# Gated cross-attention and quantised feed-forward block with residual adds

A Trainium2 kernel in raw Bass, and a series of changes to it. Each change is traced through the code, then its result is given.

The Pool, scalar, vector and tensor engines each walk the same slot loop, `for s in range(-AHEAD, LAST)`, and `events(s)` names the extra work of a slot; one slot handles a pair of heads of one batch entry. The tensor engine writes scores into turns of `ps_max` (three buffers) and `ps_exp` (two buffers of 1024 columns), the vector engine takes row maxima, the scalar engine turns scores into `probs`, and `attend` accumulates `probs` against `v_aug` in `ps_pv`. The scalar engine copies `ps_pv` to `pv_sb`, the "att" and "back" turns normalise the result and add it to `x_sb`, and a second layer norm feeds a feed-forward layer with quantised weights and activations. Counting semaphores order everything: `vec_full`/`vec_out` and `exp_full` with its release counts for bank turns, `exp_done`, `pv_done` and `pv_copied` for the attention buffers.

## The inputs

The reference program's inputs, by name, type and shape:

~~~text
x: float32 [8, 128, 256]
ctx_2048: float32 [8, 128, 256]
mask_Bx1x2048_fk1: float32 [8, 1, 256]
g_xattn: float32 [1]
g_ffn: float32 [1]
L0_xattn_Wq: float32 [128, 128]
L0_xattn_bq: float32 [128]
L0_xattn_Wk: float32 [128, 128]
L0_xattn_bk: float32 [128]
L0_xattn_Wv: float32 [128, 128]
L0_xattn_bv: float32 [128]
L0_ffn_W1: float32 [1024, 256]
L0_ffn_W2: float32 [256, 1024]
~~~

## The kernel

This version passes the check below. Parts that the changes do not touch are left out, as marked.

~~~python
from contextlib import ExitStack
import concourse.bass as bass
from concourse import mybir
F32 = mybir.dt.float32
BF16 = mybir.dt.bfloat16
F16 = mybir.dt.float16
ALU = mybir.AluOpType
ACT = mybir.ActivationFunctionType
AX_X = mybir.AxisListType.X
HD = 8
NEG = 1000000.0
EPS = 1e-5
ROUND = 1536.0
def gated_block(nc, x, ctx_in, mask, g_xattn, g_ffn, Wq, bq, Wk, bk, Wv, bv, W1, W2, out):
    B, C, T = x.shape
    H = C // HD
    FF = W1.shape[0]
    PAIRS = B // 2
    HP = H // 2
    SLOTS = B * HP
    QUADS = SLOTS // 2
    AHEAD = 7
    QH = H // 4
    MASK_ROW = HD
    SHIFT_ROW = HD + 1
    NEG_FIRST = NEG * HD ** 0.5
    FC = FF // 128
    DC = T // 128
    PROBS = 4
    VEC = 3
    WN = FF * T
    VH = 32
    V_LEN = 2 * DC * H * VH
    O_COLS = (HP + 1) * HD
    with ExitStack() as ctx:
        def sb(name, shape, dt):
            return ctx.enter_context(nc.sbuf_tensor(name, shape, dt))
        def psum(name, shape, dt):
            return ctx.enter_context(nc.psum_tensor(name, shape, dt))
        def sem(name):
            return ctx.enter_context(nc.semaphore(name))
# ... lines 42 to 98 left out
        y = sb("y", [128, T], F32)
        yq = sb("yq", [128, T], F16)
        yT = sb("yT", [128, T], BF16)
        ys = sb("ys", [128, B, 4], F32)
        hb = sb("hb", [128, FF], F32)
        hs = sb("hs", [128, B, 6], F32)
        hq = sb("hq", [128, FF], F16)
        hT = sb("hT", [128, FF], BF16)
        names = """ld_x0 ld_xe ld_x1 ld_x_rest ld_mask0 ld_mask1 ld_mask_rest ld_ce ld_mrow ld_mflat ld_wq ld_wk ld_wv ld_bias ld_bias_std ld_bv ld_gates ld_w1 ld_w2
            consts rows_clear rows_set k_mask mrow_ready wT_ready wk_T wq_T std_T v_T bias_full bias_ready bias_std mask_ready tg_ready
            ln_stats rstd_ready xn_first xn_ready first_ready first_set first_bias first_mask qk_ready v_ready v_clear
            vec_full vec_out amax_out mix_out exp_full exp_done
            shift_in pv_done pv_copied
            ln2_stats y_ready y_max y_scale yq_ready tanh_done up_out h_max h_scale hq_ready stored
            w_sum w_scaled w_rounded w_quant w_copied dve pool""".split()
        S = {n: sem(n) for n in names}
        ld_c = [sem(f"ctx_in{p}") for p in range(PAIRS)]
        qk_rows = [sem(f"qk_rows_in{p}") for p in range(PAIRS)]
        fixed_rows = [sem(f"fixed_rows_in{p}") for p in range(PAIRS)]
        PAIR_EVENTS = {"fixed": -10, "stats": -10, "xn": -9, "k": -8, "rows_k": -7, "q": -6, "rows_q": -5}
        FIRST_EVENTS = {"first2": -7, "k": -6, "q": -6, "first3": -5, "rows_k": -5, "rows_q": -5, "turn_v": -4, "copy_v": -4,
                        "mrow": -4, "load_w": -4, "v": -3, "clear": -2}
        V_AT = 3
        HALF_EVENTS = {"shift": 4 - AHEAD}
        ENTRY_EVENTS = {"att": 9, "back": 11, "y_max": 13, "y_quant": 13, "y_turn": 15, "upa": 16, "ha": 16, "ra": 17,
                        "upb": 18, "hb": 18, "rb": 19, "h_quant": 19, "h_turn": 21, "down": 23}
        W_EVENTS = {"w_sum0": 4, "w_sum1": 5, "w_sum2": 6, "w_sum3": 7, "w_total": 8, "w_round0": 9, "w_round1": 10,
                    "w_clip0": 11, "w_round2": 11, "w_round3": 12, "w_turn0": 13, "w_clip1": 13, "w_turn1": 15}
        LAST = HP * (B - 1) + 24
        def events(s):
            use = [(w, n) for n in range(2 * B) for w, at in HALF_EVENTS.items() if s == HP // 2 * n + at]
            use += [(w, 0) for w, at in FIRST_EVENTS.items() if s == at]
            use += [(w, p) for p in range(1, PAIRS) for w, at in PAIR_EVENTS.items() if s == 16 * p - AHEAD + at]
            use += [("v", p) for p in range(1, PAIRS) if s == 16 * p - V_AT]
            use += [(w[:-1], int(w[-1])) if w[-1] in "0123" else (w, 0) for w, at in W_EVENTS.items() if s == at]
            return use + [(w, b) for b in range(B) for w, at in ENTRY_EVENTS.items() if s == HP * b + at]
        def beside(g):
            return g % 2 == 1 and g < AHEAD
        MIX = ("q", "k", "shift", "y_turn", "h_turn")
# ... lines 138 to 152 left out
        FIRST_ORDER = [("k", 0), ("q", 0), ("k", 1), ("q", 1), ("k", 2), ("q", 2), ("k", 3), ("q", 3)]
        def first_bank(what, u):
            if u < 2:
                return {("k", 0): ps_pv[:], ("q", 0): ps_max[:, 2, :], ("k", 1): ps_exp[:, 1, 512:1024],
                        ("q", 1): ps_exp[:, 1, 0:512]}[what, u][:, 0:T]
            return ps_pv[:, 0:T] if what == "k" else ps_pv[:, T:2 * T]
# ... lines 159 to 161 left out
        def at_rows(rows, b, h):
            return rows[32 * (h % 4):32 * (h % 4) + 32, b // 2 % 2, h // 4, (b % 2) * T:(b % 2 + 1) * T]
        def columns(p):
            return slice(0 if p else T, 2 * T)
        @block.sync
        def _(sp):
            def load_x(b0, b1, done):
                sp.dma_start(x_sb[:, b0:b1, :], x[b0:b1].rearrange("b c t -> c b t")).then_inc(done, 16)
            def load_mask(b0, b1, done):
                sp.dma_start(mask_b[:, b0:b1, :].rearrange("p b t -> p (b t)"),
                             mask[b0:b1].rearrange("b o t -> o (b t)").to_broadcast([128, (b1 - b0) * T])).then_inc(done, 16)
            def load_ctx(p):
                sp.dma_start(c_sb[:, p, :].rearrange("c (b t) -> c b t", b=2),
                             ctx_in[2 * p:2 * p + 2].rearrange("b c t -> c b t")).then_inc(ld_c[p], 16)
            def fixed(p):
                if p < 2:
                    sp.wait_ge(S["rows_clear"], p + 1)
                else:
                    sp.wait_ge(S["exp_full"], exp_at[("exp", 2 * HP * (p - 1) - 1)] + 1)
# ... lines 181 to 189 left out
            def qk_to_rows(what, p):
                at, o = columns(p), "qk".index(what)
                rows = (q4, k4)[o]
                sp.wait_ge(S["qk_ready"], 2 * p + 2 - o)
                for j in range(4):
                    sp.dma_start(rows[32 * j:32 * j + HD, p % 2, :, at], qk[32 * j:32 * j + 32, o, at]).then_inc(qk_rows[p], 16)
# ... lines 196 to 231 left out
        def _(pool):
            n = [0]
            def link(ins):
                n[0] += 1
                ins.then_inc(S["pool"], 1)
                pool.wait_ge(S["pool"], n[0])
            def identity(eye):
                link(nc.gpsimd.memset(eye[:], 0.0))
                nc.gpsimd.affine_select(out=eye[:], in_=eye[:], compare_op=ALU.not_equal, fill=1.0, base=0,
                                        pattern=[[-1, 128]], channel_multiplier=1).then_inc(S["consts"], 1)
# ... lines 242 to 250 left out
            def inverse_std(var, r, minus):
                link(nc.gpsimd.tensor_scalar(r, var, EPS, None, ALU.add))
                return nc.gpsimd.tensor_tensor(r, r, minus, ALU.pow)
            def entry_std(i):
                pool.wait_ge(S["ln_stats"], i + 1)
                inverse_std(mv[:, i, 1:2], rstd[:, i:i + 1], minus_half[:, 0:1]).then_inc(S["rstd_ready"], 1)
            def pair_std(p):
                pool.wait_ge(S["ln_stats"], p + 2)
                if p == 1:
                    pool.wait_ge(S["xn_first"], 2)
                if p >= 2:
                    pool.wait_ge(S["xn_ready"], p - 1)
                inverse_std(mv[:, :, 1], rstd[:], minus_half[:]).then_inc(S["rstd_ready"], 1)
            def mask_first(what, u):
                pool.wait_ge(S["first_bias"], FIRST_ORDER.index((what, u)) - 3)
                rows, m = (q4, mask_b[:, 0, :]) if what == "q" else (k4, k_mask0[:])
                nc.gpsimd.tensor_tensor(rows[:, 0, u, 0:T], rows[:, 0, u, 0:T], m, ALU.mult).then_inc(S["first_mask"], 1)
            def clear_rows(p):
                nc.gpsimd.memset(k4[:, p, :, columns(p)], 0.0)
                nc.gpsimd.memset(q4[:, p, :, columns(p)], 0.0).then_inc(S["rows_clear"], 1)
# ... lines 271 to 278 left out
            def clear_v(i):
                link(nc.gpsimd.memset(v_aug[:, i], 0.0))
                ins = nc.gpsimd.memset(v_aug[:, i, 16:16 + V_LEN].rearrange("s (n d) -> s n d", d=VH)[:, :, HD:HD + 1], 1.0)
                ins.then_inc(S["v_clear"], 1)
# ... lines 283 to 298 left out
            def pair_normalise(p):
                pool.wait_ge(S["rstd_ready"], p + 2)
                pool.wait_ge(S["exp_full"], exp_at[("q", p - 1)] + 1)
                for i in range(2):
                    ins = nc.gpsimd.tensor_scalar(xn[:, i * T:(i + 1) * T], x_sb[:, 2 * p + i, :], mv[:, i, 0:1],
                                                  rstd[:, i:i + 1], ALU.subtract, ALU.mult)
                ins.then_inc(S["xn_ready"], 1)
# ... lines 306 to 313 left out
            def normalise_y(b):
                pool.wait_ge(S["ln2_stats"], b + 1)
                link(inverse_std(mv2[:, 1:2], rstd2[:], minus_half[:, 0:1]))
                nc.gpsimd.tensor_scalar(y[:], x_sb[:, b, :], mv2[:, 0:1], rstd2[:], ALU.subtract, ALU.mult).then_inc(S["y_ready"], 1)
            def quant_scale(at, floor, per):
                link(nc.gpsimd.tensor_scalar(at[1], at[0], floor, per, ALU.max, ALU.mult))
                link(nc.gpsimd.tensor_tensor(at[2], at[1], minus_one[:], ALU.pow))
# ... lines 321 to 328 left out
            def quantise_h(b):
# ... lines 330 to 336 left out
                if b >= 1:
                    pool.wait_ge(S["exp_full"], exp_at[("h_turn", b - 1)] + 1)
                nc.gpsimd.tensor_scalar(hq[:], hb[:], at[3], ROUND, ALU.mult, ALU.add).then_inc(S["hq_ready"], 1)
                nc.gpsimd.tensor_scalar(at[4], at[1], gate_mean[:], None, ALU.mult).then_inc(S["h_scale"], 1)
            for s in range(-AHEAD, LAST):
                for what, i in events(s):
# ... lines 343 to 364 left out
        def _(act):
            def load_entry(b, done):
                act.dma_start(c_sb[:, b // 2, b % 2 * T:(b % 2 + 1) * T], ctx_in[b]).then_inc(done, 16)
            load_entry(0, ld_c[0])
            act.dma_start(wqkv[:, 0, :], Wq).then_inc(S["ld_wq"], 16)
            act.wait_ge(S["consts"], 1)
            for o, bvec in ((1, bk), (0, bq)):
                act.dma_start(brow[QH * (1 - o):QH * (2 - o), :].rearrange("u (j r) -> u j r", j=4)[:, :, 0:HD],
                              bvec.rearrange("(u j d) -> u j d", u=QH, d=HD)).then_inc(S["ld_bias"], 16)
            act.wait_ge(S["consts"], 2)
            nc.scalar.activation(tg[:], ident[:, 0:2], ACT.Tanh).then_inc(S["tg_ready"], 1)
            for o, bvec in ((1, bk), (0, bq)):
                act.dma_start(brow_std[1 - o:2 - o, :].rearrange("o (jd u) -> o jd u", u=QH),
                              bvec.rearrange("(o u jd) -> o jd u", o=1, u=QH), allow_slow_non_contiguous=True).then_inc(S["ld_bias_std"], 16)
            load_entry(1, S["ld_ce"])
            def turn_q():
                act.wait_ge(S["consts"], 3)
                act.wait_ge(S["wT_ready"], 2)
                src = turn_bank["q"][:, 0:128].rearrange("c (u j d) -> c u j d", u=QH, j=4)
                dst = wT4[:, 0, :, :].rearrange("c u (j r) -> c u j r", j=4)[:, :, :, 0:HD]
                nc.scalar.activation(dst, src, ACT.Copy, scale=HD ** -0.5).then_inc(S["wq_T"], 1)
            def std_weights():
                act.wait_ge(S["wk_T"], 1)
                act.wait_ge(S["wq_T"], 1)
                for o in (1, 0):
                    src = wT4[:, o, :, :].rearrange("c u (j r) -> c u j r", j=4)[:, :, :, 0:HD]
                    dst = wT[:, o, :].rearrange("c (j d u) -> c u j d", j=4, u=QH)
                    nc.scalar.activation(dst, src, ACT.Copy).then_inc(S["std_T"], 1)
            def std_biases():
                act.wait_ge(S["bias_full"], 2)
                for o in (1, 0):
                    ins = nc.scalar.activation(biases[:, 2 * QH + 1 - o:2 * QH + 2 - o], std_bank[:, 1 - o:2 - o], ACT.Copy,
                                               scale=1.0 if o else HD ** -0.5)
                ins.then_inc(S["bias_std"], 1)
            turn_q()
            act.wait_ge(S["ld_mask0"], 16)
            act.wait_ge(S["rows_set"], 1)
            nc.scalar.activation(k_mask0[:], mask_b[:, 0, :], ACT.Identity, bias=row_by[:, 1:2],
                                 scale=row_by[:, 0:1]).then_inc(S["k_mask"], 1)
            act.wait_ge(S["ld_mrow"], 16)
            nc.scalar.activation(mrow[:, T:2 * T], mrow[:, T:2 * T], ACT.Copy, bias=-NEG, scale=NEG).then_inc(S["mrow_ready"], 1)
            std_weights()
            std_biases()
            def evac_first(what, u):
                o = "qk".index(what)
                act.wait_ge(S["first_ready"], 2 * u + 2)
                nc.scalar.activation((k4 if o else q4)[:, 0, u, 0:T], first_bank(what, u), ACT.Identity,
                                     bias=biases[:, QH * (1 - o) + u:QH * (1 - o) + u + 1]).then_inc(S["first_bias"], 1)
            act.wait_ge(S["bias_ready"], 1)
            act.wait_ge(S["bias_std"], 1)
            def add_bias(what, p):
                o, n = "qk".index(what), exp_at[(what, p)]
                act.wait_ge(S["exp_full"], n + 1)
                if p:
                    act.wait_ge(qk_rows[p - 1], 16 * 8)
                at = columns(p)
                nc.scalar.activation(qk[:, o, at], ps_exp[:, n % 2, at], ACT.Identity,
                                     bias=biases[:, 2 * QH + 1 - o:2 * QH + 2 - o]).then_inc(S["mix_out"], 1)
            def sum_weights(i):
                act.wait_ge(S["ld_w2"] if i >= 2 else S["ld_w1"], 16)
                if i:
                    act.wait_ge(S["w_sum"], i)
                nc.scalar.activation(hb[:], w_nat[i // 2][:, i % 2 * FF:(i % 2 + 1) * FF], ACT.Abs,
                                     accum_out=wsum[:, i:i + 1]).then_inc(S["w_sum"], 1)
            def round_weights(i):
                act.wait_ge(S["w_scaled"], 1)
                at = slice(i % 2 * FF, (i % 2 + 1) * FF)
                nc.scalar.activation(w_q[i // 2][:, at], w_nat[i // 2][:, at], ACT.Copy, bias=ROUND,
                                     scale=wscale[:, i // 2:i // 2 + 1]).then_inc(S["w_rounded"], 1)
            def copy_weights(w):
                n = exp_at[("w_turn", w)]
                act.wait_ge(S["exp_full"], n + 1)
                for half in range(2):
# ... lines 438 to 441 left out
                    else:
                        dst = w2T[:, 4 * half:4 * half + 4, :]
                        src = src.rearrange("f (c d) -> f c d", c=4)
                    nc.scalar.activation(dst, src, ACT.Copy, bias=-ROUND).then_inc(S["w_copied"], 1)
            for s in range(-AHEAD, LAST):
                if 0 <= s < SLOTS:
                    act.wait_ge(S["exp_full"], exp_at[("exp", s)] + 1)
                    if s >= PROBS:
                        act.wait_ge(S["pv_done"], (s - PROBS) // 2 + 1)
                    nc.scalar.activation(probs[:, s % PROBS, :], ps_exp[:, exp_at[("exp", s)] % 2, :],
                                         ACT.Exp).then_inc(S["exp_done"], 1)
                if s >= 4 and s % 4 == 0 and s <= SLOTS:
                    q = (s - 2) // 2
                    act.wait_ge(S["pv_done"], q + 1)
                    if q // 4:
                        act.wait_ge(S["vec_full"], vec_at[("att", q // 4 - 1)] + 1)
                    nc.scalar.activation(pv_sb[:, q // 2 % 2, :], ps_pv[:, 0:T], ACT.Copy).then_inc(S["pv_copied"], 1)
                for what, i in events(s):
                    if what in ("first2", "first3"):
                        evac_first("k", int(what[-1]))
                        evac_first("q", int(what[-1]))
                    if what == "turn_v":
                        act.wait_ge(S["ld_gates"], 32)
                        act.wait_ge(S["tg_ready"], 1)
                        nc.scalar.activation(tg[:], gates[:], ACT.Tanh).then_inc(S["tg_ready"], 1)
                    if what == "mrow":
                        nc.scalar.activation(mrow[:, 2 * T:], mrow[:, 2 * T:], ACT.Copy, bias=-NEG,
                                             scale=NEG).then_inc(S["mrow_ready"], 1)
                    if what == "w_sum":
                        sum_weights(i)
# ... lines 472 to 481 left out
                    if what == "shift":
                        if i >= 1:
                            act.wait_ge(S["shift_in"], 16 * i)
                        nc.scalar.activation(negm[:], bank[0:HP, 0:T], ACT.Copy).then_inc(S["mix_out"], 1)
                        act.wait_ge(S["mix_out"], mix_at[("shift", i)] + 1)
                        b, u = i // 2, i % 2 * 2
                        act.dma_start(q4[SHIFT_ROW::32, b // 2 % 2, u:u + 2, (b % 2) * T:(b % 2 + 1) * T],
                                      negm[:]).then_inc(S["shift_in"], 16)
                    if what == "y_turn":
                        if i >= 1:
# ... lines 492 to 494 left out
                    if what in ("upa", "upb"):
# ... lines 496 to 498 left out
                        at = slice(0, 512) if what == "upa" else slice(512, 1024)
                        nc.scalar.activation(hb[:, at], bank[:, 0:512], ACT.Tanh, scale=ys[:, i, 3:4]).then_inc(S["tanh_done"], 1)
                    if what == "h_turn":
                        if i >= 1:
                            act.wait_ge(S["vec_full"], vec_at[("down", i - 1)] + 1)
                        nc.scalar.activation(hT[:], bank[:, 0:512].bitcast(F16), ACT.Copy, bias=-ROUND).then_inc(S["mix_out"], 1)
        @block.vector
        def _(dve):
            n = [0]
            def link(ins):
                n[0] += 1
                ins.then_inc(S["dve"], 1)
                dve.wait_ge(S["dve"], n[0])
            def entry_stats(i):
                dve.wait_ge(S["ld_xe"] if i else S["ld_x0"], 16)
                link(nc.vector.bn_stats(stats[:, i, :], x_sb[:, i, :]))
                nc.vector.bn_aggr(mv[:, i, :], stats[:, i, :]).then_inc(S["ln_stats"], 1)
            def pair_stats(p):
                dve.wait_ge(S["ld_x_rest"] if p >= 2 else S["ld_x1"], 16)
                if p >= 2:
                    dve.wait_ge(S["xn_ready"], p - 1)
# ... lines 520 to 522 left out
                nc.vector.bn_aggr(mv[:, 1, :], stats[:, 1, :]).then_inc(S["ln_stats"], 1)
            dve.wait_ge(S["consts"], 2)
            nc.vector.tensor_reduce(row_mask[:], ident[:, MASK_ROW::32], AX_X, ALU.add)
            link(nc.vector.tensor_reduce(row_shift[:], ident[:, SHIFT_ROW::32], AX_X, ALU.add))
            link(nc.vector.tensor_scalar(row_by[:, 0:1], row_mask[:], NEG_FIRST - 1.0, 1.0, ALU.mult, ALU.add))
            nc.vector.tensor_tensor(row_by[:, 0:1], row_by[:, 0:1], row_shift[:], ALU.subtract)
            nc.vector.scalar_tensor_tensor(out=row_by[:, 1:2], in0=row_mask[:], scalar=-NEG_FIRST, in1=row_shift[:],
                                           op0=ALU.mult, op1=ALU.add).then_inc(S["rows_set"], 1)
            entry_stats(0)
            def turn_k():
                dve.wait_ge(S["consts"], 3)
                dve.wait_ge(S["wT_ready"], 1)
                src = turn_bank["k"][:, 0:128].rearrange("c (u j d) -> c u j d", u=QH, j=4)
                dst = wT4[:, 1, :, :].rearrange("c u (j r) -> c u j r", j=4)[:, :, :, 0:HD]
                nc.vector.tensor_copy(dst, src).then_inc(S["wk_T"], 1)
            def normalise_first(i):
                dve.wait_ge(S["rstd_ready"], i + 1)
                nc.vector.tensor_scalar(xn[:, i * T:(i + 1) * T], x_sb[:, i, :], mv[:, i, 0:1],
                                        rstd[:, i:i + 1], ALU.subtract, ALU.mult).then_inc(S["xn_first"], 1)
            def set_first(what, u):
                o = "qk".index(what)
                dve.wait_ge(S["first_ready"], FIRST_ORDER.index((what, u)) + 1)
                rows, m = (k4, k_mask0[:]) if o else (q4, mask_b[:, 0, :])
                nc.vector.scalar_tensor_tensor(out=rows[:, 0, u, 0:T], in0=first_bank(what, u),
                                               scalar=biases[:, QH * (1 - o) + u:QH * (1 - o) + u + 1],
                                               in1=m, op0=ALU.add, op1=ALU.mult).then_inc(S["first_set"], 1)
            def add_bias_v(p, src):
                if p == 0:
                    dve.wait_ge(S["ld_bv"], 16)
                if p < 2:
                    dve.wait_ge(S["v_clear"], p + 1)
                else:
                    dve.wait_ge(S["pv_done"], QUADS // PAIRS * (p - 1))
                out_v = v_aug[:, p % 2, 16:16 + V_LEN].rearrange("s (i h d) -> s i h d", i=2 * DC, h=H)[:, :, :, 0:HD]
                in_v = src.rearrange("s (i h d) -> s i h d", i=2 * DC, h=H)
                bias = bv_b[:].rearrange("s (i h d) -> s i h d", i=1, h=H).to_broadcast([128, 2 * DC, H, HD])
                nc.vector.tensor_tensor(out_v, in_v, bias, ALU.add).then_inc(S["vec_out"], 1)
            turn_k()
            entry_stats(1)
            normalise_first(0)
            dve.wait_ge(S["bias_full"], 1)
            nc.vector.tensor_copy(biases[:, 0:QH], bias_bank[:, 0:QH])
            nc.vector.tensor_scalar(biases[:, QH:2 * QH], bias_bank[:, QH:2 * QH], HD ** -0.5, None, ALU.mult).then_inc(S["bias_ready"], 1)
            normalise_first(1)
            dve.wait_ge(S["bias_ready"], 1)
            dve.wait_ge(S["ld_mask0"], 16)
            dve.wait_ge(S["k_mask"], 1)
            for what, u in FIRST_ORDER[0:4]:
                set_first(what, u)
            def copy_v():
                dve.wait_ge(S["wT_ready"], 4)
                nc.vector.tensor_copy(wT[:, 2, :], turn_bank["v"][:, 0:128]).then_inc(S["v_T"], 1)
                link(nc.vector.tensor_copy(mask_t[:].rearrange("s b c -> s (b c)"), turn_bank["m"][:, 0:B * DC]))
                dve.wait_ge(S["tg_ready"], 2)
                nc.vector.tensor_scalar(mask_s[:], mask_t[:], tg[:, 0:1], None, ALU.mult).then_inc(S["mask_ready"], 1)
            def half_free(g):
                n = g // 4
                if g % 4 == 0 and n >= 4:
                    dve.wait_ge(S["exp_full"], exp_at[("shift", n - 4)] + 1)
            def max_columns(g, hh):
                h = 2 * (g % HP) + hh
                return nmx[:, g // 4 % 4, :, h % 4 * 2 + h // 4 % 2]
            def row_max_beside(g):
                bank = ps_exp[:, exp_at[("max", g)] % 2, :].rearrange("t (h c s) -> t c h s", h=2, c=DC)
                dve.wait_ge(S["exp_full"], exp_at[("max", g)] + 1)
                h = 2 * (g % HP)
                at = h % 4 * 2 + h // 4 % 2
                nc.vector.tensor_reduce(nmx[:, g // 4 % 4, :, at:at + 3:2], bank, AX_X,
                                        ALU.max, negate=True).then_inc(S["amax_out"], 1)
            def row_max(g, hh):
                at = vec_at[("max", 2 * g + hh)]
                dve.wait_ge(S["vec_full"], at + 1)
                nc.vector.tensor_reduce(max_columns(g, hh), ps_max[:, at % VEC, :].rearrange("t (c s) -> t c s", c=DC), AX_X,
                                        ALU.max, negate=True).then_inc(S["vec_out"], 1)
            def weight_scales():
                at = vec_at[("w_total", 0)]
                dve.wait_ge(S["vec_full"], at + 1)
                nc.vector.tensor_scalar(wmean[:], ps_max[:, at % VEC, 0:2], 1.0 / float(WN), 1e-5, ALU.mult,
                                        ALU.max).then_inc(S["vec_out"], 1)
                dve.wait_ge(S["vec_out"], at + 1)
                nc.vector.tensor_scalar(half_mean[:], wmean[:, 0:1], 0.5, None, ALU.mult)
                nc.vector.tensor_scalar(gate_mean[:], wmean[:, 1:2], tg[:, 1:2], 1.0 / 127.0, ALU.mult, ALU.mult)
                nc.vector.reciprocal(wscale[:], wmean[:]).then_inc(S["w_scaled"], 1)
            def clip_weights(w):
                dve.wait_ge(S["w_rounded"], 2 * w + 2)
                nc.vector.tensor_scalar(w_q[w][:], w_q[w][:], ROUND - 1.0, ROUND + 1.0, ALU.max, ALU.min).then_inc(S["w_quant"], 1)
            def attention_out(b):
                at = vec_at[("att", b)]
                o_ps = ps_max[:, at % VEC, 0:2 * DC * O_COLS].rearrange("t (i n) -> t i n", i=2 * DC)
                dve.wait_ge(S["vec_full"], at + 1)
                link(nc.vector.reciprocal(rec[:], o_ps[:, :, HP * HD:O_COLS]))
                r = rec[:].rearrange("t (c f) h -> t c (f h)", c=DC)
                link(nc.vector.tensor_tensor(r, r, mask_t[:, b, :].unsqueeze(2).to_broadcast([128, DC, H]), ALU.mult))
                nc.vector.tensor_tensor(attT[:].rearrange("t (i h d) -> t i h d", i=2 * DC, h=HP),
                                        o_ps[:, :, 0:HP * HD].rearrange("t i (h d) -> t i h d", h=HP),
                                        rec[:].unsqueeze(3).to_broadcast([128, 2 * DC, HP, HD]),
                                        ALU.mult).then_inc(S["vec_out"], 1)
            def add_attention(b):
                at = vec_at[("back", b)]
                dve.wait_ge(S["vec_full"], at + 1)
                nc.vector.tensor_tensor(x_sb[:, b, :], x_sb[:, b, :], ps_max[:, at % VEC, 0:T], ALU.add).then_inc(S["vec_out"], 1)
                dve.wait_ge(S["vec_out"], at + 1)
                link(nc.vector.bn_stats(stats2[:], x_sb[:, b, :]))
                nc.vector.bn_aggr(mv2[:], stats2[:]).then_inc(S["ln2_stats"], 1)
            def y_max(b):
                dve.wait_ge(S["y_ready"], b + 1)
                nc.vector.tensor_reduce(ys[:, b, 0:1], y[:], AX_X, ALU.max, apply_absolute_value=True).then_inc(S["y_max"], 1)
            def silu(b, half):
                at = exp_at[(("upa", "upb")[half], b)]
                here = slice(512 * half, 512 * half + 512)
                dve.wait_ge(S["tanh_done"], 2 * b + half + 1)
                nc.vector.scalar_tensor_tensor(out=hb[:, here], in0=hb[:, here], scalar=1.0, in1=ps_exp[:, at % 2, 0:512],
                                               op0=ALU.add, op1=ALU.mult).then_inc(S["up_out"], 1)
            def silu_max(b, half):
                dve.wait_ge(S["up_out"], 2 * b + half + 1)
                nc.vector.tensor_reduce(hs[:, b, 5 * half:5 * half + 1], hb[:, 512 * half:512 * half + 512], AX_X, ALU.max,
                                        apply_absolute_value=True).then_inc(S["h_max"], 1)
            def add_ffn(b):
                at = vec_at[("down", b)]
                dve.wait_ge(S["h_scale"], b + 1)
                dve.wait_ge(S["vec_full"], at + 1)
                nc.vector.scalar_tensor_tensor(out=x_sb[:, b, :], in0=ps_max[:, at % VEC, 0:T], scalar=hs[:, b, 4:5],
                                               in1=x_sb[:, b, :], op0=ALU.mult, op1=ALU.add).then_inc(S["vec_out"], 1)
            for s in range(-AHEAD, LAST):
                g = s + AHEAD
# ... lines 648 to 654 left out
                for what, i in events(s):
# ... lines 656 to 660 left out
                        clip_weights(i)
                    if what == "stats":
                        pair_stats(i)
                    if what == "v":
                        at = vec_at[("v", i)]
                        dve.wait_ge(S["vec_full"], at + 1)
                        add_bias_v(i, ps_max[:, at % VEC, :])
                    if what == "att":
                        attention_out(i)
                    if what == "back":
                        add_attention(i)
                    if what == "y_max":
                        y_max(i)
                    if what == "ha":
                        silu(i, 0)
                    if what == "hb":
                        silu(i, 1)
                    if what in ("ra", "rb"):
                        silu_max(i, int(what == "rb"))
                    if what == "down":
                        add_ffn(i)
        @block.tensor
        def _(pe):
            def turn_projection(what, loaded):
                pe.wait_ge(S[loaded], 16)
                nc.tensor.transpose(turn_bank[what][:, 0:128], wqkv[:, "qkv".index(what), :], ident[:]).then_inc(S["wT_ready"], 1)
            def project(what, p, bank):
                o = "qkv".index(what)
# ... lines 689 to 693 left out
                if what in "kq" and p == 0:
                    pe.wait_ge(S["std_T"], 2 - o)
                if what == "q" and p == 0:
                    pe.wait_ge(S["xn_first"], 2)
                if what == "v" and p == 0:
                    pe.wait_ge(S["v_T"], 1)
                if what == "q":
                    if p:
                        pe.wait_ge(S["xn_ready"], p)
                    return nc.tensor.matmul(bank[:, at], wT[:, 0, :], xn[:, at], start=True, stop=True)
                if what == "k":
                    return nc.tensor.matmul(bank[:, at], wT[:, 1, :], c_sb[:, p, at], start=True, stop=True)
                for j in range(2 * DC):
                    ins = nc.tensor.matmul(bank[:, j * 128:(j + 1) * 128], c_sb[:, p, j * 128:(j + 1) * 128],
                                           wT[:, 2, :], start=True, stop=True)
                return ins
            def project_first(what, u):
                o = "qk".index(what)
                pe.wait_ge(S["wk_T" if o else "wq_T"], 1)
                if what == "q":
                    pe.wait_ge(S["xn_first"], 1)
                nc.tensor.matmul(first_bank(what, u), wT4[:, o, u, :], c_sb[:, 0, 0:T] if o else xn[:, 0:T],
                                 start=True, stop=True).then_inc(S["first_ready"], 1)
            pe.wait_ge(S["consts"], 2)
            turn_projection("k", "ld_wk")
            turn_projection("q", "ld_wq")
            pe.wait_ge(S["ld_bias"], 32)
            nc.tensor.transpose(bias_bank, brow[:], ident[0:2 * QH, 0:2 * QH]).then_inc(S["bias_full"], 1)
            pe.wait_ge(ld_c[0], 16)
            for what, u in FIRST_ORDER[0:4]:
                project_first(what, u)
            pe.wait_ge(S["ld_bias_std"], 32)
            nc.tensor.transpose(std_bank, brow_std[:], ident[0:2, 0:2]).then_inc(S["bias_full"], 1)
            def turn_v():
                pe.wait_ge(S["first_bias"], 4)
                turn_projection("v", "ld_wv")
                pe.wait_ge(S["ld_mflat"], 16)
                nc.tensor.transpose(turn_bank["m"][:, 0:B * DC], mflat[:], ident[0:16, 0:16]).then_inc(S["wT_ready"], 1)
            def take_vec(u):
                n = vec_at[u]
                if n >= VEC:
                    pe.wait_ge(S["vec_out"], n - VEC + 1)
                elif n == 1:
                    pe.wait_ge(S["bias_std"], 1)
                elif n == 2:
                    pe.wait_ge(S["first_set"], 2)
                return ps_max[:, n % VEC, :]
            def take_exp(u):
                n = exp_at[u]
                if n == 0:
                    pe.wait_ge(S["wk_T"], 1)
                    pe.wait_ge(S["wq_T"], 1)
                elif n == 1:
                    pe.wait_ge(S["first_set"], 4)
                else:
                    what, i = exp_order[n - 2]
                    if what == "exp":
                        pe.wait_ge(S["exp_done"], i + 1)
                    elif what == "max":
                        pe.wait_ge(S["amax_out"], i // 2 + 1)
                    elif what in ("upa", "upb"):
                        pe.wait_ge(S["up_out"], 2 * i + 1 + (what == "upb"))
                    elif what == "w_turn":
                        pe.wait_ge(S["w_copied"], 2 * i + 2)
                    else:
                        pe.wait_ge(S["mix_out"], mix_at[(what, i)] + 1)
                return ps_exp[:, n % 2, :]
            def weight_totals():
                bank = take_vec(("w_total", 0))
                pe.wait_ge(S["consts"], 5)
                pe.wait_ge(S["w_sum"], 4)
                for i in range(4):
                    ins = nc.tensor.matmul(bank[:, i // 2:i // 2 + 1], ones[:], wsum[:, i:i + 1], start=(i % 2 == 0), stop=(i % 2 == 1))
                ins.then_inc(S["vec_full"], 1)
            def turn_weights(w):
                bank = take_exp(("w_turn", w)).bitcast(F16)
# ... lines 770 to 786 left out
            def exp_bank(g):
                if g % 4 == 0:
                    pe.wait_ge(S["shift_in"], 16 * (g // 4 + 1))
                return take_exp(("exp", g))
            def max_scores(bank, g, hh, c):
                b, h = g // HP, 2 * (g % HP) + hh
                return nc.tensor.matmul(bank[:, c * T:(c + 1) * T], at_rows(q4, b, h)[:, c * 128:(c + 1) * 128],
                                        at_rows(k4, b, h), start=True, stop=True)
            def exp_scores(bank, g, hh, c):
                b, h = g // HP, 2 * (g % HP) + hh
                o = hh * 512 + c * T
                return nc.tensor.matmul(bank[:, o:o + T], at_rows(k4, b, h)[:, c * 128:(c + 1) * 128],
                                        at_rows(q4, b, h), start=True, stop=True)
            def attend(q, c):
                b, half = q // 4, q % 2
                if c == 0:
                    pe.wait_ge(S["exp_done"], 2 * q + 2)
                    pe.wait_ge(S["v_ready"], b // 2 + 1)
                    if half == 0 and q:
                        pe.wait_ge(S["pv_copied"], q // 2)
                for j in range(4):
                    h = 4 * (q % 4) + j
                    g = 2 * q + j // 2
                    o = (j % 2) * 512 + c * T
                    v0 = 16 + ((b % 2 * DC + c) * H + h) * VH - 16 * half
                    ins = nc.tensor.matmul(ps_pv[32 * j:32 * j + 32, 0:T], v_aug[:, b // 2 % 2, v0:v0 + 32],
                                           probs[:, g % PROBS, o:o + T], start=(half == 0 and c == 0), stop=(half == 1 and c == 1))
                if c == 1:
                    ins.then_inc(S["pv_done"], 1)
# ... lines 816 to 824 left out
            def turn_back(b):
                bank = take_vec(("back", b))
                pe.wait_ge(S["vec_out"], vec_at[("att", b)] + 1)
                for c in range(DC):
                    ins = nc.tensor.transpose(bank[:, c * 128:(c + 1) * 128], attT[:, c * 128:(c + 1) * 128], ident[:])
                ins.then_inc(S["vec_full"], 1)
# ... lines 831 to 840 left out
            def turn_y(b):
                bank = take_exp(("y_turn", b))
                pe.wait_ge(S["yq_ready"], b + 1)
                for k in range(DC):
                    ins = nc.tensor.transpose(bank[:, 64 * k:64 * (k + 1)].bitcast(F16),
                                              yq[:, k * 128:(k + 1) * 128], ident16[:])
                ins.then_inc(S["exp_full"], 1)
            def up(b, half):
                bank = take_exp((("upa", "upb")[half], b))
                pe.wait_ge(S["mix_out"], mix_at[("y_turn", b)] + 1)
                pe.wait_ge(S["w_copied"], 4)
                for k in range(DC):
# ... lines 853 to 855 left out
            def turn_h(b):
                bank = take_exp(("h_turn", b))
                pe.wait_ge(S["hq_ready"], b + 1)
                for c in range(FC):
                    ins = nc.tensor.transpose(bank[:, 64 * c:64 * (c + 1)].bitcast(F16),
                                              hq[:, c * 128:(c + 1) * 128], ident16[:])
                ins.then_inc(S["exp_full"], 1)
            def down(b):
                bank = take_vec(("down", b))
                pe.wait_ge(S["mix_out"], mix_at[("h_turn", b)] + 1)
                for c in range(FC):
                    ins = nc.tensor.matmul(bank[:, 0:T], hT[:, c * 128:(c + 1) * 128], w2T[:, c, :],
                                           start=(c == 0), stop=(c == FC - 1))
                ins.then_inc(S["vec_full"], 1)
            for s in range(-AHEAD, LAST):
                g = s + AHEAD
# ... lines 872 to 879 left out
                for c in range(DC):
# ... lines 881 to 885 left out
                    if to_max:
                        for hh in range(2):
                            ins = max_scores(to_max[hh], g, hh, c)
                            if c == DC - 1:
                                ins.then_inc(S["vec_full"], 1)
                    if to_beside is not None:
                        for hh in range(2):
                            ins = max_scores(to_beside[:, 512 * hh:512 * hh + 512], g + 1, hh, c)
                        if c == DC - 1:
                            ins.then_inc(S["exp_full"], 1)
                if s % 2 == 0 and 2 <= s <= SLOTS:
                    attend(s // 2 - 1, 0)
                    attend(s // 2 - 1, 1)
                for what, i in events(s):
                    if what == "w_total":
                        weight_totals()
                    if what == "first2":
                        pe.wait_ge(S["first_set"], 2)
                        project_first("k", 2)
                        project_first("q", 2)
                    if what == "first3":
                        pe.wait_ge(S["first_bias"], 2)
# ... lines 908 to 915 left out
                    if what == "v":
                        project(what, i, take_vec(("v", i))).then_inc(S["vec_full"], 1)
                    if what == "shift":
                        turn_shift(i)
# ... lines 920 to 931 left out
_INS = ["x", "ctx_2048", "mask_Bx1x2048_fk1", "g_xattn", "g_ffn", "L0_xattn_Wq", "L0_xattn_bq", "L0_xattn_Wk",
        "L0_xattn_bk", "L0_xattn_Wv", "L0_xattn_bv", "L0_ffn_W1", "L0_ffn_W2"]
def kernel(**inputs):
# ... lines 935 to 939 left out
    for name in _INS:
        a = np.ascontiguousarray(inputs[name])
        arrays[f"in_{name}"] = a
        args.append(nc.dram_tensor(f"in_{name}", a.shape, mybir.dt.from_np(a.dtype), kind="ExternalInput").ap())
    args.append(nc.dram_tensor("out_0", arrays["in_x"].shape, F32, kind="ExternalOutput").ap())
# ... lines 945 to 948 left out
~~~

## The check

Each version is built for the chip and then run in the instruction-level simulator with its race detector on. The run must end, and the outputs must be finite and agree with the reference within bounds. A version can fail by a data race (a PSUM bank conflict among them), a semaphore race, a deadlock, NaN or inf, wrong values, a read of memory that it has not written, or a refusal by the build. The simulator fills memory that was never written with NaN and refuses most reads of bytes that still belong to an earlier tile.

## Change 1, to the kernel above

~~~diff
--- before.py
+++ after.py
@@ -120,7 +120,7 @@
                         "mrow": -4, "load_w": -4, "v": -3, "clear": -2}
         V_AT = 3
         HALF_EVENTS = {"shift": 4 - AHEAD}
-        ENTRY_EVENTS = {"att": 9, "back": 11, "y_max": 13, "y_quant": 13, "y_turn": 15, "upa": 16, "ha": 16, "ra": 17,
+        ENTRY_EVENTS = {"att": 10, "back": 11, "y_max": 13, "y_quant": 13, "y_turn": 15, "upa": 16, "ha": 16, "ra": 17,
                         "upb": 18, "hb": 18, "rb": 19, "h_quant": 19, "h_turn": 21, "down": 23}
         W_EVENTS = {"w_sum0": 4, "w_sum1": 5, "w_sum2": 6, "w_sum3": 7, "w_total": 8, "w_round0": 9, "w_round1": 10,
                     "w_clip0": 11, "w_round2": 11, "w_round3": 12, "w_turn0": 13, "w_clip1": 13, "w_turn1": 15}
@@ -450,8 +450,8 @@
                         act.wait_ge(S["pv_done"], (s - PROBS) // 2 + 1)
                     nc.scalar.activation(probs[:, s % PROBS, :], ps_exp[:, exp_at[("exp", s)] % 2, :],
                                          ACT.Exp).then_inc(S["exp_done"], 1)
-                if s >= 4 and s % 4 == 0 and s <= SLOTS:
-                    q = (s - 2) // 2
+                if s >= 5 and s % 4 == 1 and s < SLOTS + 2:
+                    q = (s - 3) // 2
                     act.wait_ge(S["pv_done"], q + 1)
                     if q // 4:
                         act.wait_ge(S["vec_full"], vec_at[("att", q // 4 - 1)] + 1)
@@ -893,9 +893,8 @@
                             ins = max_scores(to_beside[:, 512 * hh:512 * hh + 512], g + 1, hh, c)
                         if c == DC - 1:
                             ins.then_inc(S["exp_full"], 1)
-                if s % 2 == 0 and 2 <= s <= SLOTS:
-                    attend(s // 2 - 1, 0)
-                    attend(s // 2 - 1, 1)
+                if 2 <= s < SLOTS + 2:
+                    attend(s // 2 - 1, s % 2)
                 for what, i in events(s):
                     if what == "w_total":
                         weight_totals()
~~~

The two halves of each `attend` now run in successive slots instead of one, the `ps_pv` to `pv_sb` copy moves one slot later, and "att" moves from 9 to 10. Two things are to be checked: whether each `pv_sb` copy still waits for the `attend` calls that complete its `ps_pv` group, and whether `pv_done` still protects `probs` from being overwritten without a circular wait.

`attend` opens a `ps_pv` group with `start=(half == 0 and c == 0)` and closes it with `stop=(half == 1 and c == 1)`, so a group is an even `q` and the odd one after it. `attend(q, 1)` now stands in slot 2q+3, and its last matmul raises `pv_done`. The copy runs in slots 5, 9, 13 with `q` = 1, 3, 5 and awaits `pv_done` of q+1, which that closing matmul supplies. The next group opens in slot 2q+4 and awaits `pv_copied` of (q+1)//2, this copy included. Each copy sees one finished group, and an entry's last copy, in slot 8b+9, stands before "att" in slot 8b+10.

`attend(q, c)` reads the `probs` of g = 2q and 2q+1 in both chunks. Exp `s` overwrites the slot of s-4 and awaits `pv_done` of (s-4)//2+1, raised only after chunk 1, in tensor slot s-1 or earlier. In return, `attend(q, 0)` in slot 2q+2 awaits exps through 2q+1, and chunk 1 has no wait of its own. These waits point to earlier slots, and the copy's same-slot `attend` needs no exp after 2q+1, so no circle forms.

Verdict: it passes the check.

Result: the version passed the check.

## Change 2, on top of change 1

~~~diff
--- before.py
+++ after.py
@@ -108,7 +108,7 @@
             consts rows_clear rows_set k_mask mrow_ready wT_ready wk_T wq_T std_T v_T bias_full bias_ready bias_std mask_ready tg_ready
             ln_stats rstd_ready xn_first xn_ready first_ready first_set first_bias first_mask qk_ready v_ready v_clear
             vec_full vec_out amax_out mix_out exp_full exp_done
-            shift_in pv_done pv_copied
+            shift_in pv_done pv_copied pv_masked
             ln2_stats y_ready y_max y_scale yq_ready tanh_done up_out h_max h_scale hq_ready stored
             w_sum w_scaled w_rounded w_quant w_copied dve pool""".split()
         S = {n: sem(n) for n in names}
@@ -120,7 +120,7 @@
                         "mrow": -4, "load_w": -4, "v": -3, "clear": -2}
         V_AT = 3
         HALF_EVENTS = {"shift": 4 - AHEAD}
-        ENTRY_EVENTS = {"att": 10, "back": 11, "y_max": 13, "y_quant": 13, "y_turn": 15, "upa": 16, "ha": 16, "ra": 17,
+        ENTRY_EVENTS = {"mask_t": 9, "att": 11, "y_max": 13, "y_quant": 13, "y_turn": 15, "upa": 16, "ha": 16, "ra": 17,
                         "upb": 18, "hb": 18, "rb": 19, "h_quant": 19, "h_turn": 21, "down": 23}
         W_EVENTS = {"w_sum0": 4, "w_sum1": 5, "w_sum2": 6, "w_sum3": 7, "w_total": 8, "w_round0": 9, "w_round1": 10,
                     "w_clip0": 11, "w_round2": 11, "w_round3": 12, "w_turn0": 13, "w_clip1": 13, "w_turn1": 15}
~~~

The change adds a semaphore `pv_masked`, puts a "mask_t" event at 9 in `ENTRY_EVENTS`, moves "att" to 11 and drops "back", leaving the engine code as it was. Two things are to be checked: whether the read of `pv_sb` for "att" at 11 still precedes its overwriting by the next entry, and whether `ln2_stats` still reaches the count that `normalise_y` awaits.

The groups of entry b reach `pv_sb` in scalar slots 8b+5 and 8b+9. The next entry's first copy has `q` = 4b+5, stands in slot 8b+13, and awaits `vec_full` of `vec_at[("att", q // 4 - 1)] + 1`, the turn of entry b. "att" in slot 8b+11 lies before it, so the read precedes the overwrite.

`ln2_stats` is raised by the `bn_aggr` in `add_attention`, whose call stands under `if what == "back":`. No event table holds "back" any more, so `add_attention(0)` is not issued. On Pool `normalise_y(0)`, which raises `y_ready`, also stands under `if what == "back":` and is not issued either, so `y_ready` stays 0.

In slot 13 `y_max(0)` awaits `y_ready` of 1 and parks the vector engine with all its later `vec_out` increments. With `vec_out` frozen at N, `take_vec` admits turn N+2 and parks the tensor engine at turn N+3. Scores stop, and the scalar engine parks on `exp_full`. The attention term is also no longer added to `x_sb`, but values are compared only after a run ends.

Verdict: it deadlocks.

Result: the version deadlocked.

~~~text
DeadlockException: Deadlock detected!
simulate(): machine quiescent with 49 timeline(s) still parked — deadlock:
  core 0 I-102: parked on SemWait { wait: SyncWait { sync_type: semaphore, id: 149, ant_name: Some("exp_full"), wait_mode: sem_ge_imm, wait_value: Some(29), wait_reg: None }, receive_overhead_ns: 0 }
  core 0 I-1082: parked on SemWait { wait: SyncWait { sync_type: semaphore, id: 156, ant_name: Some("y_ready"), wait_mode: sem_ge_imm, wait_value: Some(1), wait_reg: None }, receive_overhead_ns: 7 }
  core 0 I-1084: parked on DeviceAcquire { device: Engine { engine: DVE, component: WAIT_STAGE }, role: OTHER, parts: DeviceParts { mask: 65535, mode: 0 } }
  core 0 I-1086: parked on DeviceAcquire { device: Engine { engine: DVE, component: WAIT_STAGE }, role: OTHER, parts: DeviceParts { mask: 65535, mode: 0 } }
[cut]
~~~

## Change 3, on top of change 1

~~~diff
--- before.py
+++ after.py
@@ -120,7 +120,7 @@
                         "mrow": -4, "load_w": -4, "v": -3, "clear": -2}
         V_AT = 3
         HALF_EVENTS = {"shift": 4 - AHEAD}
-        ENTRY_EVENTS = {"att": 10, "back": 11, "y_max": 13, "y_quant": 13, "y_turn": 15, "upa": 16, "ha": 16, "ra": 17,
+        ENTRY_EVENTS = {"att": 9, "back": 11, "y_max": 13, "y_quant": 13, "y_turn": 15, "upa": 16, "ha": 16, "ra": 17,
                         "upb": 18, "hb": 18, "rb": 19, "h_quant": 19, "h_turn": 21, "down": 23}
         W_EVENTS = {"w_sum0": 4, "w_sum1": 5, "w_sum2": 6, "w_sum3": 7, "w_total": 8, "w_round0": 9, "w_round1": 10,
                     "w_clip0": 11, "w_round2": 11, "w_round3": 12, "w_turn0": 13, "w_clip1": 13, "w_turn1": 15}
~~~

The "att" event returns from 10 to 9, the slot in which the second half of an entry's last `attend` and the matching `pv_sb` copy now run. Two things are to be checked: whether the tensor engine issues that `attend` and all the copy needs before "att" waits for the copy, and whether `vec_at` still gives "att" and "back" `ps_max` turns that every engine follows.

In tensor slot 8b+9 the call is `attend(s // 2 - 1, s % 2)`, that is `attend(4b+3, 1)`, and it stands above `for what, i in events(s):`. With `c` at 1 it holds no wait, and its last matmul brings `pv_done` to 4b+4. The scalar copy of that slot has `q` = 4b+3 and awaits just that count, and for b above 0 also `vec_full` of the previous "att", issued in slot 8b+1. The exp ahead of the copy awaits `pv_done` of 4b+3, raised in slot 8b+7; its scores come from `exp_scores`, which takes the chunk of the loop above `attend`. The copy's needs are therefore issued before "att".

`take_vec`, `attention_out`, `add_attention` and the copy all look up `vec_at` by name, and these engines walk the same `events(s)`. "att" in 8b+9 precedes "back" in 8b+11 on each. `turn_back` awaits `vec_out` of `vec_at[("att", b)] + 1`, raised by the multiply that writes `attT`, and `take_vec` reuses a bank only at `vec_out` of n-2. Both turns stay in step.

Verdict: it passes the check.

Result: the version passed the check.
